# A change to a kernel

A Trainium2 kernel in raw Bass for eight cores. Each change is traced through the code before it is run; then its result is given, and at the end why.

## The inputs

From the reference program:

~~~python
kernel_name = 'mk_decoder_preln_d1_seqx_r8_8c12b9'
~~~

The reference program's inputs, by name, type and shape, before any split over the cores:

~~~text
x: float32 [8, 128, 512]
ctx_4096: float32 [8, 128, 512]
mask_BxSxS2_bk0: bool [8, 128, 128]
L0_attn_Wq: float32 [512, 512]
L0_attn_Wk: float32 [128, 512]
L0_attn_Wv: float32 [128, 512]
L0_attn_Wo: float32 [512, 512]
L0_xattn_position_bias: float32 [32, 128, 128]
L0_xattn_ln_weight: float32 [512]
L0_xattn_w_q: float32 [4096, 512]
L0_xattn_w_k: float32 [4096, 512]
L0_xattn_w_v: float32 [4096, 512]
L0_xattn_w_out: float32 [512, 4096]
L0_ffn_weight: float32 [512, 512]
L0_ffn_bias: float32 [512]
L0_ffn_lora_A: float32 [3, 16, 512]
L0_ffn_lora_B: float32 [3, 512, 16]
L0_ffn_lora_start_indices: int32 [4]
~~~

## The kernel

This version passes the check below. Parts that the changes do not touch are left out, as marked.

~~~python
from contextlib import ExitStack
import concourse.bass as bass
from concourse import mybir
F32 = mybir.dt.float32
F32R = mybir.dt.float32r
U8 = mybir.dt.uint8
I32 = mybir.dt.int32
ALU = mybir.AluOpType
ACT = mybir.ActivationFunctionType
AX = mybir.AxisListType
CORES = 8
P = 128
D = 512
EC = D // P
EPS = 1e-5
# ... lines 16 to 24 stand in the diff
WCOLS = EC * D
RANK = 48
LOW = 64
# ... lines 28 to 37 stand in the diff
C_SINQ, C_COSK, C_SINK = C_COSQ + SD, C_COSQ + 2 * SD, C_COSQ + 3 * SD
NCONST = C_COSQ + 4 * SD
def build(nc, x, ctxt, loads, posbias, mask, lnw, ffn, ffn_bias, lora, starts, consts, out):
    with ExitStack() as ctx:
        def sb(name, shape, dt=F32, scope=ctx):
            return scope.enter_context(nc.sbuf_tensor(name, shape, dt))
        def sem(name):
# ... lines 45 to 52 stand in the diff
        ident, causal = cst[:, C_IDENT:C_IDENT + P], cst[:, C_CAUSAL:C_CAUSAL + P]
        cT = sb("cT", [P, D])
        cTH, cTL = sb("cTH", [P, D], F32R), sb("cTL", [P, D], F32R)
# ... lines 56 to 58 left out
        xTH, xTL = sb("xTH", [P, D], F32R), sb("xTL", [P, D], F32R)
        xT = sb("xT", [P, D])
# ... lines 61 to 71 stand in the diff
        shift = sb("shift", [P, 1])
        rms, mhalf = sb("rms", [P, 1]), sb("mhalf", [P, 1])
        lnw_b, bias_b = sb("lnw_b", [P, D]), sb("bias_b", [P, D])
        mask8 = sb("mask8", [P, P], U8)
        madd, valid = sb("madd", [P, P]), sb("valid", [P, 1])
        lora_in = sb("lora_in", [LROWS, 2 * D + 2])
        la, lb, rowc = lora_in[:, 0:D], lora_in[:, D:2 * D], lora_in[:, 2 * D:2 * D + 2]
# ... lines 79 to 95 stand in the diff
        QT = [sb(f"QT{i}", [P, D], scope=ca) for i in range(2)]
        cP = [sb(f"cP{i}", [P, D], scope=ca) for i in range(2)]
# ... lines 98 to 102 left out
        s_ring = [[sem(f"ring_loaded{i}_half{h}") for h in range(2)] for i in range(RING)]
        s_x, s_const, s_ctx, s_small, s_lora = (sem(n) for n in (
            "x_loaded", "consts_loaded", "ctx_loaded", "small_loaded", "lora_loaded"))
        s_lnw, s_bias, s_mask, s_ffn = (sem(n) for n in ("lnw_loaded", "bias_loaded", "mask_loaded", "ffn_loaded"))
# ... lines 107 to 113 stand in the diff
        half_set, ms_step, rms_ready = sem("half_set"), sem("mean_square"), sem("rms_ready")
        xn_done, x_t = sem("x_normalised"), sem("x_transposed")
# ... lines 116 to 133 stand in the diff
        ones_set, w_sum, f_sum, shift_done, f_shift = (sem(n) for n in (
            "ones_set", "weff_summed", "ffn_column_sums", "shift", "ffn_shifted"))
        def at_least(eng, s, n):
            if n > 0:
                eng.wait_ge(s, n)
        def slot(w):
            i = LOADS.index(w)
            return ring[i % RING], s_ring[i % RING], 16 * (i // RING + 1)
        def blocks(ap, n=GH):
# ... lines 143 to 155 stand in the diff
                    for i in range(n)]
        def cols(heads):
            return slice(heads[0] * P, (heads[-1] + 1) * P)
        def wait_high(eng, w, h):
            eng.wait_ge(w_hi, 2 * SPLITS.index(w) + h + 1)
        def wait_low(eng, w, h):
            n = 2 * SPLITS.index(w) + h + 1
            eng.wait_ge(w_lo_dve, n)
            eng.wait_ge(w_lo_pool, n)
# ... lines 165 to 167 left out
        def chunk(t, e, n=D):
            return t[:, e * n:(e + 1) * n]
        def width(kind):
            return 2 * SKV * SD if kind == "SKV" else D
        def low(eng, e_, w, e, done):
# ... lines 173 to 175 left out
            e_.tensor_tensor(chunk(WL[j % SETS], e, n), chunk(r, e, n), chunk(WH[j % SETS], e, n).bitcast(F32), ALU.subtract)\
              .then_inc(done, 1)
# ... lines 178 to 216 stand in the diff
                sp.dma_start(out[:, c], acc[:, c]).then_inc(s_out, 16)
            sp.wait_ge(s_out, 2 * 16)
        @block.tensor
        def _(pe):
            mm = nc.tensor.matmul
            def transposes(src, dst, n, done):
# ... lines 223 to 244 stand in the diff
                for e in range(EC):
                    if e % 2 == 0:
                        pe.wait_ge(s[e // 2], loaded)
# ... lines 248 to 250 left out
                i.then_inc(done, 1)
            def project(kind, g):
                n = PROJ.index((kind, g))
                if n >= 2:
                    k, h = PROJ[n - 2]
                    if k == "V":
                        pe.wait_ge(v_out, h + 1)
# ... lines 258 to 363 stand in the diff
                    i = mm(bS[g % 2][:, c], QT[g % 2][:, c], KT[:, k], start=True, stop=True)
# ... lines 365 to 372 stand in the diff
                        c = slice(h * P, (h + 1) * P)
                        i = nc.tensor.transpose(b[:, c], cP[g % 2][:, c], ident)
                    i.then_inc(c_t, 1)
            def c_values(g):
                if g == 0:
                    pe.wait_ge(v_out, GROUPS)
# ... lines 379 to 389 left out
            def c_output(g, half):
                H, L = split_of(("O", g))
                heads = range(2 * half, 2 * half + 2)
                n = [n for n, part, *_b in parts(g) if heads[0] in part][0]
# ... lines 394 to 400 stand in the diff
                for h in heads:
                    mm(bOUT[:], chunk(OTL[g % 2], h, P), chunk(H, h), start=False, stop=False)
                wait_low(pe, ("O", g), half)
# ... lines 404 to 409 left out
            for g in range(GROUPS - 2):
# ... lines 411 to 416 left out
                if g:
# ... lines 418 to 423 stand in the diff
            c_output(last - 3, 0)
# ... lines 425 to 443 left out
            for i in range(2):
# ... lines 445 to 454 left out
                pe.wait_ge(weff_lo, EC)
# ... lines 456 to 459 left out
        def _(act):
# ... lines 461 to 482 stand in the diff
                if kind == "Q":
                    at_least(act, c_s, g - 1)
                dst = KT[:, g * D:(g + 1) * D] if kind == "K" else QT[g % 2][:]
# ... lines 486 to 540 stand in the diff
                act.wait_ge(c_max, g + 1)
                for h in range(GH):
                    c = cP[g % 2][:, h * P:(h + 1) * P]
                    i = nc.scalar.activation(c, c, ACT.Exp, bias=cmax[g % 2][:, h:h + 1],
                                             accum_out=csum[g % 2][:, h:h + 1])
                i.then_inc(c_exp, 1)
            def c_out_hi(g):
                at_least(act, c_out, g - 1)
                for n, heads, _t, b in parts(g):
                    act.wait_ge(c_pv, n)
                    copy(OTH[g % 2][:, cols(heads)], b[:, cols(heads)]).then_inc(c_ohi, 1)
# ... lines 552 to 557 stand in the diff
                if g:
# ... lines 559 to 568 left out
            act.wait_ge(weff_done, EC)
# ... lines 570 to 578 stand in the diff
            v = nc.vector
# ... lines 580 to 590 left out
            def values_out(g):
                dve.wait_ge(proj_done, PROJ.index(("V", g)) + 1)
                v.tensor_copy(V[:, g * D:(g + 1) * D], bP[1][:]).then_inc(v_out, 1)
# ... lines 594 to 706 stand in the diff
            stats(1, acc)
# ... lines 708 to 710 left out
            v.tensor_tensor(acc[:], acc[:], row[:], ALU.add).then_inc(hadd, 1)
            dve.wait_ge(rms_ready, 1)
            dve.wait_ge(s_lnw, 16)
# ... lines 714 to 722 stand in the diff
                at_least(dve, c_t, g - 1)
                v.tensor_tensor(cP[g % 2][:], bS[g % 2][:], chunk(pb[g // 4], g % 4), ALU.add).then_inc(c_add, 1)
                dve.wait_ge(c_add, g + 1)
                v.tensor_reduce(cmax[g % 2][:], blocks(cP[g % 2][:]), AX.X, ALU.max, negate=True).then_inc(c_max, 1)
# ... lines 727 to 747 left out
            for g in range(GROUPS - 2):
# ... lines 749 to 754 left out
                if g:
# ... lines 756 to 765 stand in the diff
            c_add_max(last)
# ... lines 767 to 772 left out
            lows("O", 7)
# ... lines 774 to 780 stand in the diff
                v.tensor_tensor(row[:, c], bOUT[:, c], acc[:, c], ALU.add).then_inc(xn_done, 1)
            dve.wait_ge(xn_done, 4)
# ... lines 783 to 802 left out
        def _(pool):
# ... lines 804 to 816 left out
            def lows(kind, g=0):
                for e in range(1, EC, 2):
                    low(pool, g_, (kind, g), e, w_lo_pool)
            def bias_mask(g):
                pool.wait_ge(madd_done, 1)
                pool.wait_ge(s_pb[g // 4], 16)
                c = blocks(chunk(pb[g // 4], g % 4))
                g_.tensor_tensor(c, c, bcast(madd[:], GH), ALU.add).then_inc(bm_done, 1)
            def c_normalise(g):
                pool.wait_ge(c_rv, g + 1)
                c = blocks(cP[g % 2][:])
# ... lines 828 to 863 stand in the diff
            rsqrt(2)
# ... lines 865 to 869 left out
    low, high = 1024 / 4.0, 1024 / 1.0
# ... lines 871 to 888 left out
def kernel(**inputs):
# ... lines 890 to 893 left out
    def on_partitions(wT):
        return wT.reshape(EC, P, -1).transpose(1, 0, 2).reshape(P, -1)
# ... lines 896 to 906 stand in the diff
        "ffn_bias": a["L0_ffn_bias"],
# ... lines 908 to 929 left out
~~~

## The check

Each version is built for the chip and then run in the instruction-level simulator with its race detector on. The run must end, and the outputs must be finite and agree with the reference within bounds. A version can fail by a data race, a semaphore race, a deadlock, NaN or inf, wrong values, a read of memory that it has not written, or a refusal by the build. The simulator fills memory that was never written with NaN and refuses most reads of bytes that still belong to an earlier tile. The race detector takes semaphore waits and drains, with what follows from them, as order. Queue order serves between TensorE's matmuls and transposes, except in the row-tile case below; on another engine it does not order a compute instruction's write after an earlier compute instruction's read, whatever the distance. It also counts as data races, when nothing orders them, two engines on one PSUM bank and 32-partition quadrant, reads included; two matmuls from different row tiles of one tiling mode into one bank and quadrant; and two Pool instructions in which different Q7 cores both read or both write the same 16 partitions, the cores being counted from each operand's start partition. A wait on an engine's compute instruction covers its earlier compute instructions. Most reads of SBUF or PSUM bytes last written under another tensor's name are refused, padding included.

## Change 1, to the kernel above

~~~diff
--- before.py
+++ after.py
@@ -16,9 +16,11 @@
 MASKED = -1e30
 SH, SKV, SD = 32, 8, 16
 GR = SH // SKV
-PARTS = 4
-SROWS = PARTS * SD
-STEPS = 8
+SPAD = 2 * SD
+BLK = 2
+TILES = SKV // BLK
+STEPS = SKV
+WARMERS = 24
 SSCALE = SD ** -0.5
 XH, GH = 32, 4
 GROUPS = XH // GH
@@ -28,10 +30,10 @@
 LROWS = LOW + RANK
 PROJ = [(k, g) for g in range(GROUPS) for k in "KV"] + [("Q", g) for g in range(GROUPS)]
 KQ = [p for p in PROJ if p[0] != "V"]
-LOADS = PROJ[:2] + [("SQ", 0), ("SKV", 0)] + PROJ[2:2 * GROUPS - 2] + [("SO", 0)] + PROJ[2 * GROUPS - 2:2 * GROUPS + 2]
-for _g in range(GROUPS + 2):
-    LOADS = LOADS + [("Q", _g + 2)] * (_g + 2 < GROUPS) + [("O", _g - 2)] * (_g >= 2)
-SPLITS = [w for w in LOADS if w[0] not in "KQ"]
+LOADS = [("SQ", 0), ("SKV", 0)] + PROJ[:2 * GROUPS - 4] + [("SO", 0)] + PROJ[2 * GROUPS - 4:2 * GROUPS + 4]
+for _g in range(GROUPS):
+    LOADS = LOADS + [("O", _g)] + [("Q", _g + 4)] * (_g + 4 < GROUPS)
+SPLITS = [w for w in LOADS if w[0] in ("V", "O")]
 SETS = 3
 RING = 7
 C_IDENT, C_CAUSAL, C_COSQ = 0, P, 2 * P
@@ -45,8 +47,9 @@
             return ctx.enter_context(nc.semaphore(name))
         bank = [ctx.enter_context(nc.psum_tensor(f"bank{i}", [P, D], F32)) for i in range(8)]
         bP, bS, bT, bO, bJ, bW = bank[0:2], bank[2:4], bank[4], bank[5], bank[6], bank[7]
+        bSS = [bank[2], bank[3], bank[6], bank[7]]
         bSUM = bank[3]
-        bOT, bOUT, bL = bank[5], bank[6], (bank[2], bank[3], bank[7], bank[4])
+        bOT, bOUT, bL = bank[5], bank[6], bank[7]
         acc = sb("acc", [P, D])
         row = sb("row", [P, D])
         cst = sb("cst", [P, NCONST])
@@ -61,11 +64,14 @@
         KT = sb("KT", [P, XH * P])
         V = sb("V", [P, XH * P])
         qs = ExitStack()
-        qpad, qT = sb("qpad", [P, SH * SROWS], scope=qs), sb("qT", [P, SH * SROWS], F32R, qs)
+        qpad, qT = sb("qpad", [P, SH * SPAD], scope=qs), sb("qT", [P, SH * SPAD], scope=qs)
         qs.close()
+        ffn_w = sb("ffn_w", [P, WCOLS])
+        wsum = sb("wsum", [P, D])[:]
+        ps = ExitStack()
+        sPT = [sb(f"sPT{i}", [P, D], scope=ps) for i in range(STEPS)]
+        ps.close()
         pb = [sb(f"pb{i}", [P, GROUPS // 2 * D]) for i in range(2)]
-        weff = sb("weff", [P, WCOLS])
-        ffn_w = sb("ffn_w", [P, WCOLS])
         st6 = sb("st6", [P, 18])
         mv = sb("mv", [P, 6])
         veps, rstd = sb("veps", [P, 3]), sb("rstd", [P, 3])
@@ -79,17 +85,17 @@
         lA, lBH, lBL = sb("lA", [LROWS, D], F32R), sb("lBH", [LROWS, D], F32R), sb("lBL", [LROWS, D], F32R)
         st_i, st_f = sb("st_i", [LROWS, 4], I32), sb("st_f", [LROWS, 4])
         cnt, coef = sb("cnt", [LROWS, 5]), sb("coef", [LROWS, 1])
-        ones, wsum = madd, ffn_w[:, 0:D]
+        ones = madd
+        warm = sb("warm", [P, P])
         sa = ExitStack()
-        kpad, kT = sb("kpad", [P, D], scope=sa), sb("kT", [P, D], F32R, sa)
+        kpad, kT = sb("kpad", [P, SKV * SPAD], scope=sa), sb("kT", [P, SKV * SPAD], scope=sa)
         kr = [sb(f"kr{i}", [P, P], scope=sa) for i in range(2)]
-        qr = sb("qr", [P, D], scope=sa)
-        vS = sb("vS", [P, P], scope=sa)
-        sP = [sb(f"sP{i}", [P, D], scope=sa) for i in range(3)]
-        sPT = [sb(f"sPT{i}", [P, D], scope=sa) for i in range(2)]
-        smax = [sb(f"smax{i}", [P, 4], scope=sa) for i in range(3)]
+        qr = [sb(f"qr{i}", [P, D], scope=sa) for i in range(2)]
+        vpad = sb("vpad", [P, SKV * SPAD], scope=sa)
+        sP = [sb(f"sP{i}", [P, D], scope=sa) for i in range(4)]
+        smax = [sb(f"smax{i}", [P, 4], scope=sa) for i in range(4)]
         ssum, srec = sb("ssum", [P, SH], scope=sa), sb("srec", [P, SH], scope=sa)
-        so = sb("so", [P, D], scope=sa)
+        rx, rT, soT = (sb(n, [P, D], scope=sa) for n in ("rx", "rT", "soT"))
         sa.close()
         FH, FL = WH[len(SPLITS) % SETS], WL[len(SPLITS) % SETS]
         ca = ExitStack()
@@ -107,7 +113,7 @@
         s_pb = [sem(f"posbias_loaded{i}") for i in range(2)]
         s_out = sem("out_stored")
         proj_done, kq_out, v_out = (sem(n) for n in ("projected", "kq_evacuated", "v_evacuated"))
-        x_hi, x_lo, x_out = sem("x_high"), sem("x_low"), sem("x_evacuated")
+        x_out = sem("x_evacuated")
         w_hi, w_lo_dve, w_lo_pool = sem("weights_high"), sem("weights_low_dve"), sem("weights_low_pool")
         ctx_hi, ctx_lo = sem("ctx_high"), sem("ctx_low")
         st_done, mv_done, ve_done, rstd_done = (sem(n) for n in ("stats", "moments", "var_eps", "rstd"))
@@ -116,18 +122,19 @@
         hid, hadd = sem("hidden"), sem("hidden_added")
         p_sq, p_skv, q_part, q_rope, k_part, k_rope, v_self = (sem(n) for n in (
             "self_q", "self_kv", "q_part", "q_rope", "k_part", "k_rope", "self_v_evac"))
-        q_zero, q_hi, q_lo, k_hi, k_lo = (sem(n) for n in ("q_zeroed", "q_high", "q_low", "k_high", "k_low"))
+        warm_set, pad_zero = sem("warm_set"), sem("pads_zeroed")
         q_t, k_t, qt_dve, qt_act, kt_out = (sem(n) for n in (
             "q_transposed", "k_transposed", "qT_evac_dve", "qT_evac_act", "kT_evac"))
         s_s, s_add, s_max, s_exp, s_t, s_pt, s_pv = (sem(n) for n in (
             "s_scores", "s_masked", "s_max", "s_exp", "s_transposed", "s_pt_evac", "s_pv"))
-        o_rec, o_norm, p_so, so_add = (sem(n) for n in ("o_recip", "o_norm", "self_out", "self_added"))
+        o_rec, o_rx, o_t, o_rt, o_norm, p_so, so_add = (sem(n) for n in (
+            "o_recip", "o_recip_wide", "o_recip_transposed", "o_recip_evac", "o_norm", "self_out", "self_added"))
         valid_done, madd_done, bm_done = sem("valid_done"), sem("mask_add"), sem("bias_mask")
         c_s, c_add, c_max, c_exp, c_rec, c_rv, c_norm, c_t, c_pt, c_pv, c_ohi, c_olo, c_out = (sem(n) for n in (
             "c_scores", "c_added", "c_max", "c_exp", "c_recip", "c_recip_valid", "c_norm", "c_transposed", "c_pt_evac",
             "c_pv", "c_ohigh", "c_olow", "c_out"))
-        co, co_done, l_zero, l_hi, l_lo, l_mm, l_out, weff_done = (sem(n) for n in (
-            "coef", "lora_scaled", "lora_zeroed", "lora_high", "lora_low", "lora_mm", "lora_evac", "weff_done"))
+        co, co_done, l_zero, l_hi, l_lo, l_mm, weff_done = (sem(n) for n in (
+            "coef", "lora_scaled", "lora_zeroed", "lora_high", "lora_low", "lora_mm", "weff_done"))
         bias_add, f_y, f_o = sem("bias_added"), sem("ffn_mm"), sem("ffn_sum")
         weff_hi, weff_lo = sem("weff_high"), sem("weff_low")
         out_hi, out_lo = sem("out_high"), sem("out_low")
@@ -143,13 +150,6 @@
             return ap.rearrange("p (n t) -> p n t", n=n)
         def bcast(ap, n):
             return ap.unsqueeze(1).to_broadcast([P, n, ap.shape[1]])
-        def heads_of(G, j):
-            kv = 2 * j + G // GR
-            return kv, GR * kv + G % GR
-        def part(t, first, step):
-            return t[:].rearrange("p (n c d) -> p n c d", c=PARTS, d=SD)[:, :, first:first + step + 1:step]
-        def twice(ap, n):
-            return blocks(ap, n).unsqueeze(2).to_broadcast([P, n, 2, SD])
         def parts(g):
             n = 2 if g == GROUPS - 1 else 1
             return [(g + i + 1, range(i * GH // n, (i + 1) * GH // n), (bT, bank[7])[i], (bank[2], bank[0])[i] if n > 1 else bOT)
@@ -178,39 +178,44 @@
         block = ctx.enter_context(nc.Block())
         @block.sync
         def _(sp):
-            sp.dma_start(cT[:], ctxt).then_inc(s_ctx, 16)
+            sp.dma_start(acc[:], x).then_inc(s_x, 16)
+            sp.dma_start(cst[:], consts).then_inc(s_const, 16)
             for i, (kind, g) in enumerate(LOADS):
                 if i >= RING:
                     w = LOADS[i - RING]
-                    if w[0] in "KQ":
+                    if w[0] in ("V", "O"):
+                        wait_low(sp, w, 1)
+                    elif w[0] in ("K", "Q"):
                         sp.wait_ge(proj_done, PROJ.index(w) + 1)
                     else:
-                        wait_low(sp, w, 1)
+                        sp.wait_ge({"SQ": p_sq, "SKV": p_skv, "SO": p_so}[w[0]], 1)
                 r, s, _n = slot((kind, g))
                 src = loads[kind]
-                if kind in "KVQO":
+                if kind in ("K", "V", "Q", "O"):
                     src = src[g]
                 n = src.shape[1] // 2
                 for h in range(2):
                     sp.dma_start(r[:, h * n:(h + 1) * n], src[:, h * n:(h + 1) * n]).then_inc(s[h], 16)
-                if (kind, g) == ("K", 0):
-                    sp.dma_start(acc[:], x).then_inc(s_x, 16)
-                    sp.dma_start(cst[:], consts).then_inc(s_const, 16)
-                if (kind, g) == ("K", 3):
+                if kind == "SKV":
+                    sp.dma_start(cT[:], ctxt).then_inc(s_ctx, 16)
+                if (kind, g) == ("K", 5):
+                    sp.dma_start(lnw_b[:], lnw.partition_broadcast(P)).then_inc(s_lnw, 16)
+                if kind == "SO":
+                    sp.dma_start(mask8[:], mask).then_inc(s_mask, 16)
+                if (kind, g) == ("Q", 0):
+                    sp.wait_ge(s_pv, 1)
+                    sp.dma_start(pb[0][:], posbias[0]).then_inc(s_pb[0], 16)
+                if (kind, g) == ("Q", 2):
                     sp.dma_start(st_i[:], starts.partition_broadcast(LROWS)).then_inc(s_small, 16)
                     sp.dma_start(lora_in[:], lora).then_inc(s_lora, 16)
-                if (kind, g) == ("K", 5):
-                    sp.dma_start(lnw_b[:], lnw.partition_broadcast(P)).then_inc(s_lnw, 16)
+                if (kind, g) == ("O", 0):
+                    sp.wait_ge(s_pv, 2)
+                    sp.dma_start(pb[1][:], posbias[1]).then_inc(s_pb[1], 16)
+                if (kind, g) == ("Q", 4):
+                    sp.wait_ge(s_s, BLK)
+                    sp.dma_start(ffn_w[:], ffn).then_inc(s_ffn, 16)
+                if (kind, g) == ("Q", 6):
                     sp.dma_start(bias_b[:], ffn_bias.partition_broadcast(P)).then_inc(s_bias, 16)
-                if (kind, g) == ("V", 4):
-                    sp.dma_start(mask8[:], mask).then_inc(s_mask, 16)
-                    sp.wait_ge(q_t, GR)
-                    sp.dma_start(pb[0][:], posbias[0]).then_inc(s_pb[0], 16)
-                if (kind, g) == ("Q", 1):
-                    sp.wait_ge(s_s, STEPS)
-                    sp.dma_start(pb[1][:], posbias[1]).then_inc(s_pb[1], 16)
-                if (kind, g) == ("Q", 2):
-                    sp.dma_start(ffn_w[:], ffn).then_inc(s_ffn, 16)
             for i in range(2):
                 c = slice(i * D // 2, (i + 1) * D // 2)
                 sp.wait_ge(f_o, i + 1)
@@ -223,22 +228,28 @@
                 for e in range(n):
                     i = nc.tensor.transpose(dst[:, e * P:(e + 1) * P], src[:, e * P:(e + 1) * P], ident)
                 i.then_inc(done, 1)
-            def split_product(out_ap, w, rows, done):
+            def split_product(out_ap, w, done):
                 H, L = split_of(w)
-                n = width(w[0])
-                aH, aL, high, low = (xTH, xTL, x_hi, x_lo) if rows else (cTH, cTL, ctx_hi, ctx_lo)
-                pe.wait_ge(high, max(rows, 1))
+                pe.wait_ge(ctx_hi, 1)
                 for e in range(EC):
                     if e % 2 == 0:
                         wait_high(pe, w, e // 2)
-                    mm(out_ap, chunk(aH, e, P), chunk(H, e, n), start=e == 0, stop=False)
-                pe.wait_ge(low, max(rows, 1))
+                    mm(out_ap, chunk(cTH, e, P), chunk(H, e), start=e == 0, stop=False)
+                pe.wait_ge(ctx_lo, 1)
                 for e in range(EC):
-                    mm(out_ap, chunk(aL, e, P), chunk(H, e, n), start=False, stop=False)
+                    mm(out_ap, chunk(cTL, e, P), chunk(H, e), start=False, stop=False)
                 for e in range(EC):
                     if e % 2 == 0:
                         wait_low(pe, w, e // 2)
-                    i = mm(out_ap, chunk(aH, e, P), chunk(L, e, n), start=False, stop=e == EC - 1)
+                    i = mm(out_ap, chunk(cTH, e, P), chunk(L, e), start=False, stop=e == EC - 1)
+                i.then_inc(done, 1)
+            def plain_product(out_ap, w, lhsT, done):
+                r, s, loaded = slot(w)
+                n = width(w[0])
+                for e in range(EC):
+                    if e % 2 == 0:
+                        pe.wait_ge(s[e // 2], loaded)
+                    i = mm(out_ap, chunk(lhsT, e, P), chunk(r, e, n), start=e == 0, stop=e == EC - 1)
                 i.then_inc(done, 1)
             def turned_product(out, w, rhs, done):
                 r, s, loaded = slot(w)
@@ -258,106 +269,106 @@
                     else:
                         pe.wait_ge(kq_out, KQ.index((k, h)) + 1)
                 if kind == "V":
-                    split_product(bP[n % 2][:], (kind, g), 0, proj_done)
+                    split_product(bP[n % 2][:], (kind, g), proj_done)
                 elif kind == "K":
                     pe.wait_ge(s_ctx, 16)
                     turned_product(bP[n % 2], (kind, g), cT, proj_done)
                 else:
-                    pe.wait_ge(x_out, 1)
+                    pe.wait_ge(x_out, 2)
                     turned_product(bP[n % 2], (kind, g), xT, proj_done)
             def lora_product(e):
                 pe.wait_ge(l_hi, 2)
                 pe.wait_ge(l_lo, 2)
-                mm(bL[e][:], chunk(lA, e, P), lBH[:], start=True, stop=False)
-                mm(bL[e][:], chunk(lA, e, P), lBL[:], start=False, stop=True).then_inc(l_mm, 1)
-            def self_project():
-                split_product(bW[:], ("SQ", 0), 1, p_sq)
-                split_product(bO[:, 0:2 * P], ("SKV", 0), 1, p_skv)
-            def self_turn_q():
-                pe.wait_ge(q_lo, 1)
-                pe.wait_ge(x_lo, 1)
-                for r, b in enumerate((bS[0], bS[1], bT, bJ)):
-                    transposes(qpad[:, r * D:(r + 1) * D], b, 4, q_t)
-            def self_turn_k():
-                pe.wait_ge(k_lo, 1)
-                pe.wait_ge(q_part, 3)
-                transposes(kpad, bW, 4, k_t)
-            def s_scores(G):
-                rows, r = slice(SROWS * (G // GR), SROWS * (G // GR + 1)), G % GR
-                if G == 0:
+                if e == 0:
+                    pe.wait_ge(so_add, 1)
+                at_least(pe, weff_done, e)
+                mm(bL[:], chunk(lA, e, P), lBH[:], start=True, stop=False)
+                mm(bL[:], chunk(lA, e, P), lBL[:], start=False, stop=True).then_inc(l_mm, 1)
+            def self_turn():
+                pe.wait_ge(q_rope, 1)
+                for i in range(2):
+                    transposes(qpad[:, i * D:(i + 1) * D], bS[i], 4, q_t)
+                pe.wait_ge(k_rope, 1)
+                transposes(kpad, bJ, BLK, k_t)
+            def s_scores(b):
+                if b == 0:
+                    pe.wait_ge(qt_dve, 1)
+                    pe.wait_ge(qt_act, 1)
                     pe.wait_ge(kt_out, 1)
-                if G < 4:
-                    pe.wait_ge((qt_dve, qt_act)[r // 2], r % 2 + 1)
-                at_least(pe, s_add, G - 1)
-                for j in range(4):
-                    c = slice(j * P, (j + 1) * P)
-                    i = mm(bS[G % 2][:, c], chunk(qT, r)[rows, c], kT[rows, c], start=True, stop=True)
+                    pe.wait_ge(q_part, 3)
+                else:
+                    pe.wait_ge(s_add, TILES * b)
+                for r in range(GR):
+                    for j in range(TILES):
+                        rows = slice(SPAD * j, SPAD * (j + 1))
+                        i = mm(bSS[j][:, r * P:(r + 1) * P], chunk(qT, BLK * r + b, P)[rows], chunk(kT, b, P)[rows],
+                               start=True, stop=True)
                 i.then_inc(s_s, 1)
             def s_probs_t(G):
                 pe.wait_ge(s_exp, G + 1)
-                if G == 0:
-                    pe.wait_ge(qt_act, 1)
                 at_least(pe, s_pt, G)
-                transposes(sP[G % 3], bT, 4, s_t)
-            def s_values(G):
-                pe.wait_ge(s_pt, G + 1)
-                if G == 0:
-                    pe.wait_ge(v_self, 1)
+                transposes(sP[G % 4], bT, 4, s_t)
+            def s_values(b):
+                pe.wait_ge(s_pt, TILES * (b + 1))
+                if b == 0:
+                    pe.wait_ge(v_self, BLK)
                     pe.wait_ge(k_part, 3)
-                for j in range(4):
-                    kv, head = heads_of(G, j)
-                    i = mm(bO[:, head * SD:(head + 1) * SD], sPT[G % 2][:, j * P:(j + 1) * P],
-                           vS[:, kv * SD:(kv + 1) * SD], start=True, stop=True)
+                for j in range(TILES):
+                    G = TILES * b + j
+                    i = mm(bO[SPAD * j:SPAD * (j + 1), :], vpad[:, G * SPAD:(G + 1) * SPAD], sPT[G][:],
+                           start=b == 0, stop=b == BLK - 1)
                 i.then_inc(s_pv, 1)
-            def self_output():
-                pe.wait_ge(kt_out, 1)
-                split_product(bW[:], ("SO", 0), 2, p_so)
-            project("K", 0)
+            def self_turn_sums():
+                pe.wait_ge(o_rx, 1)
+                pe.wait_ge(s_add, STEPS)
+                transposes(rx, bJ, GR, o_t)
+            pe.wait_ge(warm_set, 1)
+            for _i in range(WARMERS):
+                mm(bW[:, 0:P], warm[:], warm[:], start=True, stop=True)
             pe.wait_ge(s_const, 16)
             pe.wait_ge(xn_done, 1)
             transposes(row, bJ, EC, x_t)
+            pe.wait_ge(x_out, 1)
+            plain_product(bW[:], ("SQ", 0), xT, p_sq)
+            plain_product(bO[:, 0:2 * P], ("SKV", 0), xT, p_skv)
+            project("K", 0)
+            self_turn()
+            s_scores(0)
             project("V", 0)
-            self_project()
             project("K", 1)
+            s_probs_t(0)
             project("V", 1)
-            self_turn_q()
-            self_turn_k()
+            s_probs_t(1)
             project("K", 2)
-            s_scores(0)
             s_scores(1)
+            s_probs_t(2)
             project("V", 2)
-            for G in range(STEPS):
-                if G + 2 < STEPS:
-                    s_scores(G + 2)
-                s_probs_t(G)
-                if G:
-                    s_values(G - 1)
-                if G < STEPS - 1:
-                    project(*PROJ[6 + G])
-            s_values(STEPS - 1)
+            s_probs_t(3)
+            s_values(0)
+            project("K", 3)
+            s_probs_t(4)
+            project("V", 3)
+            s_probs_t(5)
+            project("K", 4)
+            s_probs_t(6)
+            project("V", 4)
+            s_probs_t(7)
+            project("K", 5)
+            s_values(1)
+            self_turn_sums()
+            project("V", 5)
+            pe.wait_ge(o_norm, 1)
+            plain_product(bW[:], ("SO", 0), soT, p_so)
+            project("K", 6)
             project("V", 6)
-            pe.wait_ge(o_norm, 1)
-            pe.wait_ge(qt_act, 2)
-            transposes(so, bJ, EC, x_t)
-            pe.wait_ge(s_add, STEPS)
-            lora_product(0)
-            lora_product(1)
-            self_output()
+            pe.wait_ge(xn_done, 2)
+            transposes(row, bJ, EC, x_t)
             project("K", 7)
             project("V", 7)
-            pe.wait_ge(xn_done, 2)
-            pe.wait_ge(x_lo, 2)
-            transposes(row, bJ, EC, x_t)
-            pe.wait_ge(so_add, 1)
-            pe.wait_ge(s_pt, STEPS)
-            lora_product(2)
             project("Q", 0)
             project("Q", 1)
-            lora_product(3)
             def c_scores(g):
                 pe.wait_ge(kq_out, GROUPS + g + 1)
-                if g < 2:
-                    pe.wait_ge(l_out, g + 1)
                 at_least(pe, c_add, g - 1)
                 for h in range(GH):
                     c, k = slice(h * P, (h + 1) * P), slice((GH * g + h) * P, (GH * g + h + 1) * P)
@@ -365,8 +376,8 @@
                 i.then_inc(c_s, 1)
             def c_probs_t(g):
                 pe.wait_ge(c_norm, g + 1)
-                if g == 0:
-                    pe.wait_ge(l_out, EC)
+                if g == GROUPS - 1:
+                    pe.wait_ge(weff_done, EC)
                 at_least(pe, c_pt, g)
                 for _n, heads, b, _v in parts(g):
                     for h in heads:
@@ -394,7 +405,7 @@
                 pe.wait_ge(c_ohi, n)
                 wait_high(pe, ("O", g), half)
                 if (g, half) == (0, 0):
-                    pe.wait_ge(x_out, 1)
+                    pe.wait_ge(x_out, 2)
                 for h in heads:
                     mm(bOUT[:], chunk(OTH[g % 2], h, P), chunk(H, h), start=(g, h) == (0, 0), stop=False)
                 pe.wait_ge(c_olo, n)
@@ -418,6 +429,7 @@
                     c_values(g - 1)
                 if g >= 2:
                     c_output(g - 2, 1)
+                    lora_product(g - 2)
             last = GROUPS - 1
             c_probs_t(last - 2)
             c_scores(last)
@@ -461,22 +473,20 @@
             def copy(dst, src):
                 return nc.scalar.activation(dst, src, ACT.Copy)
             def high(kind, g=0):
-                j, n = SPLITS.index((kind, g)), 2 * width(kind)
+                j, n = SPLITS.index((kind, g)), 2 * D
                 r, s, loaded = slot((kind, g))
                 if j >= SETS:
                     k, h = SPLITS[j - SETS]
                     if k == "O":
                         act.wait_ge(c_out, h + 1)
-                    elif k in "KVQ":
+                    else:
                         act.wait_ge(proj_done, PROJ.index((k, h)) + 1)
-                    else:
-                        act.wait_ge({"SQ": p_sq, "SKV": p_skv, "SO": p_so}[k], 1)
                 for i in range(2):
                     act.wait_ge(s[i], loaded)
                     copy(chunk(WH[j % SETS], i, n), chunk(r, i, n)).then_inc(w_hi, 1)
-            def rows_high(n):
+            def rows_out(n):
                 act.wait_ge(x_t, n)
-                copy(xTH[:], bJ[:]).then_inc(x_hi, 1)
+                copy(xT[:], bJ[:]).then_inc(x_out, 1)
             def turned_out(kind, g):
                 n = PROJ.index((kind, g))
                 act.wait_ge(proj_done, n + 1)
@@ -486,55 +496,44 @@
                 copy(dst, bP[n % 2][:]).then_inc(kq_out, 1)
             def s_exps(G):
                 act.wait_ge(s_max, G + 1)
-                for j in range(4):
-                    _kv, head = heads_of(G, j)
-                    c = sP[G % 3][:, j * P:(j + 1) * P]
-                    i = nc.scalar.activation(c, c, ACT.Exp, bias=smax[G % 3][:, j:j + 1],
-                                             accum_out=ssum[:, head:head + 1])
+                for r in range(GR):
+                    c, k = sP[G % 4][:, r * P:(r + 1) * P], SKV * r + BLK * (G % TILES) + G // TILES
+                    i = nc.scalar.activation(c, c, ACT.Exp, bias=smax[G % 4][:, r:r + 1], accum_out=ssum[:, k:k + 1])
                 i.then_inc(s_exp, 1)
+            rows_out(1)
             act.wait_ge(s_ctx, 16)
             copy(cTH[:], cT[:]).then_inc(ctx_hi, 1)
+            turned_out("K", 0)
+            act.wait_ge(q_t, 2)
+            copy(qT[:, D:2 * D], bS[1][:]).then_inc(qt_act, 1)
+            act.wait_ge(k_t, 1)
+            copy(kT[:], bJ[:, 0:SKV * SPAD]).then_inc(kt_out, 1)
             high("V", 0)
-            turned_out("K", 0)
-            rows_high(1)
-            high("SQ")
-            high("SKV")
+            s_exps(0)
             high("V", 1)
-            act.wait_ge(q_rope, 1)
-            act.wait_ge(q_zero, 1)
-            copy(part(qpad, 0, 2).bitcast(F32R), twice(qr[:], SH)).then_inc(q_hi, 1)
+            s_exps(1)
             turned_out("K", 1)
-            act.wait_ge(k_rope, 1)
-            copy(part(kpad, 0, 1).bitcast(F32R), twice(kr[0][:], SKV)).then_inc(k_hi, 1)
-            for i, b in enumerate((bT, bJ)):
-                act.wait_ge(q_t, i + 3)
-                copy(qT[:, (i + 2) * D:(i + 3) * D], b[:]).then_inc(qt_act, 1)
-            act.wait_ge(k_t, 1)
-            copy(kT[:], bW[:]).then_inc(kt_out, 1)
+            s_exps(2)
             high("V", 2)
+            s_exps(3)
             turned_out("K", 2)
-            s_exps(0)
-            for G in range(STEPS):
-                if G % 2 and G > 1:
-                    turned_out("K", 3 + G // 2)
-                if G + 1 < STEPS:
-                    s_exps(G + 1)
-                if G == 0:
-                    turned_out("K", 3)
-                if G == STEPS - 2:
-                    act.wait_ge(s_lora, 16)
-                    copy(lA[:], la).then_inc(l_hi, 1)
-                    act.wait_ge(co_done, 1)
-                    copy(lBH[:], lb).then_inc(l_hi, 1)
-                if G == STEPS - 1:
-                    high("SO")
-                if G % 2 == 0:
-                    high("V", 3 + G // 2)
-            rows_high(2)
+            s_exps(4)
+            high("V", 3)
+            s_exps(5)
+            turned_out("K", 3)
+            s_exps(6)
+            high("V", 4)
+            s_exps(7)
+            turned_out("K", 4)
+            high("V", 5)
+            act.wait_ge(o_t, 1)
+            copy(rT[:], bJ[:]).then_inc(o_rt, 1)
+            turned_out("K", 5)
+            high("V", 6)
+            turned_out("K", 6)
             high("V", 7)
+            rows_out(2)
             turned_out("K", 7)
-            act.wait_ge(x_t, 3)
-            copy(xT[:], bJ[:]).then_inc(x_out, 1)
             turned_out("Q", 0)
             turned_out("Q", 1)
             def c_exps(g):
@@ -552,6 +551,11 @@
             highs = [(), (), (("O", 1),), (("O", 2),), (("O", 3), ("O", 4)), (("O", 5),)]
             for g in range(GROUPS - 2):
                 c_exps(g)
+                if g == 0:
+                    act.wait_ge(s_lora, 16)
+                    copy(lA[:], la).then_inc(l_hi, 1)
+                    act.wait_ge(co_done, 1)
+                    copy(lBH[:], lb).then_inc(l_hi, 1)
                 if g == 1:
                     high("O", 0)
                 turned_out("Q", g + 2)
@@ -570,9 +574,9 @@
             act.wait_ge(c_out, GROUPS - 2)
             for i in range(2):
                 c = slice(2 * i * D, 2 * (i + 1) * D)
-                copy(FH[:, c], weff[:, c]).then_inc(weff_hi, 1)
+                copy(FH[:, c], ffn_w[:, c]).then_inc(weff_hi, 1)
             for i, b in enumerate((bT, bank[7])):
-                act.wait_ge(x_t, 4 + i)
+                act.wait_ge(x_t, 3 + i)
                 copy(xTH[:, 2 * i * P:2 * (i + 1) * P], b[:, 0:2 * P]).then_inc(out_hi, 1)
         @block.vector
         def _(dve):
@@ -594,113 +598,91 @@
             def lows(kind, g=0):
                 for e in range(0, EC, 2):
                     low(dve, v, (kind, g), e, w_lo_dve)
-            def self_q_out(i):
-                dve.wait_ge(q_t, i + 1)
-                v.tensor_copy(qT[:, i * D:(i + 1) * D], bS[i][:]).then_inc(qt_dve, 1)
             def s_mask_max(G):
-                dve.wait_ge(s_s, G + 1)
-                at_least(dve, s_t, G - 2)
-                v.scalar_tensor_tensor(out=blocks(sP[G % 3][:]), in0=blocks(bS[G % 2][:]), scalar=SSCALE,
-                                       in1=bcast(causal, 4), op0=ALU.mult, op1=ALU.add).then_inc(s_add, 1)
+                dve.wait_ge(s_s, G // TILES + 1)
+                at_least(dve, s_t, G - 3)
+                v.scalar_tensor_tensor(out=blocks(sP[G % 4][:]), in0=blocks(bSS[G % TILES][:]), scalar=SSCALE,
+                                       in1=bcast(causal, GR), op0=ALU.mult, op1=ALU.add).then_inc(s_add, 1)
                 dve.wait_ge(s_add, G + 1)
-                v.tensor_reduce(smax[G % 3][:], blocks(sP[G % 3][:]), AX.X, ALU.max, negate=True).then_inc(s_max, 1)
+                v.tensor_reduce(smax[G % 4][:], blocks(sP[G % 4][:]), AX.X, ALU.max, negate=True).then_inc(s_max, 1)
             def s_probs_out(G):
                 dve.wait_ge(s_t, G + 1)
-                at_least(dve, s_pv, G - 1)
-                v.tensor_copy(sPT[G % 2][:], bT[:]).then_inc(s_pt, 1)
-            def rows_low(n):
-                dve.wait_ge(x_hi, n)
-                v.tensor_tensor(xTL[:], bJ[:], xTH[:].bitcast(F32), ALU.subtract).then_inc(x_lo, 1)
-            def lora_out(e):
-                dve.wait_ge(l_mm, e + 1)
-                v.tensor_copy(chunk(weff, e), bL[e][:]).then_inc(l_out, 1)
-            dve.wait_ge(ctx_hi, 1)
-            v.tensor_tensor(cTL[:], cT[:], cTH[:].bitcast(F32), ALU.subtract).then_inc(ctx_lo, 1)
+                v.tensor_copy(sPT[G][:], bT[:]).then_inc(s_pt, 1)
+            v.memset(warm[:], 0.0).then_inc(warm_set, 1)
             dve.wait_ge(s_x, 16)
             stats(0, acc)
             moments(0)
             normalise(0).then_inc(xn_done, 1)
-            lows("V", 0)
-            rows_low(1)
-            lows("SQ")
-            values_out(0)
-            lows("SKV")
             h2 = SD // 2
             cosq, sinq, cosk, sink = (cst[:, c:c + SD] for c in (C_COSQ, C_SINQ, C_COSK, C_SINK))
             def over(ap):
                 return ap.unsqueeze(1).unsqueeze(1).to_broadcast([P, GR, SKV, ap.shape[1]])
             q = bW[:].rearrange("p (k r d) -> p r k d", k=SKV, r=GR)
-            q0, q1 = (t[:].rearrange("p (r k d) -> p r k d", k=SKV, r=GR) for t in (qr, so))
+            q0, q1 = (t[:].rearrange("p (r k d) -> p r k d", k=SKV, r=GR) for t in qr)
             dve.wait_ge(s_const, 16)
             dve.wait_ge(p_sq, 1)
             v.tensor_tensor(q0, q, over(cosq), ALU.mult).then_inc(q_part, 1)
             v.tensor_tensor(q1[:, :, :, 0:h2], q[:, :, :, h2:SD], over(sinq[:, 0:h2]), ALU.mult).then_inc(q_part, 1)
             v.tensor_tensor(q1[:, :, :, h2:SD], q[:, :, :, 0:h2], over(sinq[:, h2:SD]), ALU.mult).then_inc(q_part, 1)
             dve.wait_ge(q_part, 3)
-            v.tensor_tensor(qr[:], qr[:], so[:], ALU.add).then_inc(q_rope, 1)
-            lows("V", 1)
+            dve.wait_ge(pad_zero, 1)
+            v.tensor_tensor(blocks(qpad[:], SH)[:, :, 0:SD], blocks(qr[0][:], SH), blocks(qr[1][:], SH), ALU.add)\
+             .then_inc(q_rope, 1)
             k, k0, k1 = blocks(bO[:, 0:P], SKV), blocks(kr[0][:], SKV), blocks(kr[1][:], SKV)
             dve.wait_ge(p_skv, 1)
             v.tensor_tensor(k0, k, bcast(cosk, SKV), ALU.mult).then_inc(k_part, 1)
             v.tensor_tensor(k1[:, :, 0:h2], k[:, :, h2:SD], bcast(sink[:, 0:h2], SKV), ALU.mult).then_inc(k_part, 1)
             v.tensor_tensor(k1[:, :, h2:SD], k[:, :, 0:h2], bcast(sink[:, h2:SD], SKV), ALU.mult).then_inc(k_part, 1)
             dve.wait_ge(k_part, 3)
-            v.tensor_tensor(kr[0][:], kr[0][:], kr[1][:], ALU.add).then_inc(k_rope, 1)
-            dve.wait_ge(q_hi, 1)
-            ql, kh = blocks(qpad[:], SH), part(kpad, 0, 1)
-            v.tensor_tensor(ql[:, :, SD:2 * SD], blocks(qr[:], SH), ql[:, :, 0:SD], ALU.subtract).then_inc(q_lo, 1)
-            dve.wait_ge(k_hi, 1)
-            v.tensor_tensor(part(kpad, 2, 1), twice(kr[0][:], SKV), kh, ALU.subtract).then_inc(k_lo, 1)
-            v.tensor_copy(vS[:], bO[:, P:2 * P]).then_inc(v_self, 1)
-            self_q_out(0)
-            self_q_out(1)
+            dve.wait_ge(pad_zero, 2)
+            v.tensor_tensor(blocks(kpad[:], SKV)[:, :, 0:SD], k0, k1, ALU.add).then_inc(k_rope, 1)
+            dve.wait_ge(pad_zero, 3)
+            for b in range(BLK):
+                v.tensor_copy(blocks(vpad[:, b * P:(b + 1) * P], TILES)[:, :, b * SD:(b + 1) * SD],
+                              blocks(bO[:, P + b * TILES * SD:P + (b + 1) * TILES * SD], TILES)).then_inc(v_self, 1)
+            dve.wait_ge(ctx_hi, 1)
+            v.tensor_tensor(cTL[:], cT[:], cTH[:].bitcast(F32), ALU.subtract).then_inc(ctx_lo, 1)
+            dve.wait_ge(q_t, 1)
+            v.tensor_copy(qT[:, 0:D], bS[0][:]).then_inc(qt_dve, 1)
+            s_mask_max(0)
+            lows("V", 0)
+            s_mask_max(1)
+            s_mask_max(2)
+            s_mask_max(3)
+            values_out(0)
+            lows("V", 1)
+            s_probs_out(0)
             values_out(1)
+            s_probs_out(1)
             lows("V", 2)
-            s_mask_max(0)
-            s_mask_max(1)
-            for G in range(STEPS):
-                if G + 2 < STEPS:
-                    s_mask_max(G + 2)
-                s_probs_out(G)
-                if G % 2 == 0:
-                    values_out(2 + G // 2)
-                if G == STEPS - 3:
-                    dve.wait_ge(s_small, 16)
-                    dve.wait_ge(s_lora, 16)
-                    v.tensor_copy(st_f[:], st_i[:]).then_inc(co, 1)
-                    dve.wait_ge(co, 1)
-                    v.tensor_scalar(cnt[:, 0:4], st_f[:], rowc[:, 0:1], None, ALU.is_le).then_inc(co, 1)
-                    dve.wait_ge(co, 2)
-                    v.tensor_reduce(cnt[:, 4:5], cnt[:, 0:4], AX.X, ALU.add).then_inc(co, 1)
-                    dve.wait_ge(co, 3)
-                    v.tensor_scalar(coef[:], cnt[:, 4:5], rowc[:, 1:2], None, ALU.is_equal).then_inc(co, 1)
-                    dve.wait_ge(co, 4)
-                    v.tensor_scalar(lb, lb, coef[:, 0:1], None, ALU.mult).then_inc(co_done, 1)
-                if G == STEPS - 2:
-                    dve.wait_ge(l_hi, 1)
-                    v.tensor_tensor(lA[LOW:LROWS], la[LOW:LROWS], lA[LOW:LROWS].bitcast(F32), ALU.subtract).then_inc(l_lo, 1)
-                    dve.wait_ge(l_hi, 2)
-                    dve.wait_ge(l_zero, 1)
-                    v.tensor_tensor(lBL[0:RANK], lb[0:RANK], lBH[0:RANK].bitcast(F32), ALU.subtract).then_inc(l_lo, 1)
-                if G == STEPS - 1:
-                    dve.wait_ge(s_exp, STEPS)
-                    v.reciprocal(srec[:], ssum[:]).then_inc(o_rec, 1)
-                    dve.wait_ge(o_rec, 1)
-                    dve.wait_ge(s_pv, STEPS)
-                    v.tensor_tensor(blocks(so[:], SH), blocks(bO[:], SH), srec[:].unsqueeze(2).to_broadcast([P, SH, SD]),
-                                    ALU.mult).then_inc(o_norm, 1)
-                    lows("SO")
-                if G % 2 == 0:
-                    lows("V", 3 + G // 2)
-                if G == 2:
-                    dve.wait_ge(s_mask, 16)
-                    v.tensor_reduce(valid[:], mask8[:], AX.X, ALU.max).then_inc(valid_done, 1)
-                    v.tensor_scalar(madd[:], mask8[:], 1.0, -MASKED, ALU.subtract, ALU.mult).then_inc(madd_done, 1)
-            rows_low(2)
-            values_out(6)
-            lora_out(0)
-            lora_out(1)
-            lows("V", 7)
+            s_mask_max(4)
+            s_probs_out(2)
+            s_mask_max(5)
+            values_out(2)
+            s_probs_out(3)
+            s_mask_max(6)
+            lows("V", 3)
+            s_probs_out(4)
+            s_mask_max(7)
+            values_out(3)
+            s_probs_out(5)
+            lows("V", 4)
+            s_probs_out(6)
+            values_out(4)
+            s_probs_out(7)
+            dve.wait_ge(s_exp, STEPS)
+            v.reciprocal(srec[:], ssum[:]).then_inc(o_rec, 1)
+            dve.wait_ge(o_rec, 1)
+            v.tensor_copy(blocks(rx[:], SH), srec[:].unsqueeze(2).to_broadcast([P, SH, SD])).then_inc(o_rx, 1)
+            lows("V", 5)
+            dve.wait_ge(s_pv, BLK)
+            dve.wait_ge(o_rt, 1)
+            v.tensor_tensor(soT[:], bO[:], rT[:], ALU.mult).then_inc(o_norm, 1)
+            values_out(5)
+            dve.wait_ge(s_mask, 16)
+            v.tensor_reduce(valid[:], mask8[:], AX.X, ALU.max).then_inc(valid_done, 1)
+            v.tensor_scalar(madd[:], mask8[:], 1.0, -MASKED, ALU.subtract, ALU.mult).then_inc(madd_done, 1)
+            lows("V", 6)
             dve.wait_ge(p_so, 1)
             v.tensor_tensor(acc[:], bW[:], acc[:], ALU.add).then_inc(so_add, 1)
             dve.wait_ge(so_add, 1)
@@ -714,9 +696,26 @@
             dve.wait_ge(hadd, 1)
             v.scalar_tensor_tensor(out=row[:], in0=row[:], scalar=rms[:, 0:1], in1=lnw_b[:],
                                    op0=ALU.mult, op1=ALU.mult).then_inc(xn_done, 1)
+            values_out(6)
+            lows("V", 7)
             values_out(7)
-            lora_out(2)
-            lora_out(3)
+            def lora_parts():
+                dve.wait_ge(s_small, 16)
+                dve.wait_ge(s_lora, 16)
+                v.tensor_copy(st_f[:], st_i[:]).then_inc(co, 1)
+                dve.wait_ge(co, 1)
+                v.tensor_scalar(cnt[:, 0:4], st_f[:], rowc[:, 0:1], None, ALU.is_le).then_inc(co, 1)
+                dve.wait_ge(co, 2)
+                v.tensor_reduce(cnt[:, 4:5], cnt[:, 0:4], AX.X, ALU.add).then_inc(co, 1)
+                dve.wait_ge(co, 3)
+                v.tensor_scalar(coef[:], cnt[:, 4:5], rowc[:, 1:2], None, ALU.is_equal).then_inc(co, 1)
+                dve.wait_ge(co, 4)
+                v.tensor_scalar(lb, lb, coef[:, 0:1], None, ALU.mult).then_inc(co_done, 1)
+                dve.wait_ge(l_hi, 1)
+                v.tensor_tensor(lA[LOW:LROWS], la[LOW:LROWS], lA[LOW:LROWS].bitcast(F32), ALU.subtract).then_inc(l_lo, 1)
+                dve.wait_ge(l_hi, 2)
+                dve.wait_ge(l_zero, 1)
+                v.tensor_tensor(lBL[0:RANK], lb[0:RANK], lBH[0:RANK].bitcast(F32), ALU.subtract).then_inc(l_lo, 1)
             def c_add_max(g):
                 dve.wait_ge(c_s, g + 1)
                 dve.wait_ge(bm_done, g + 1)
@@ -756,10 +755,13 @@
                     c_out_lo(g - 1)
                 for w in late[g]:
                     lows(*w)
-                if 1 <= g <= EC:
-                    e = g - 1
+                if g == 0:
+                    lora_parts()
+                if g >= 2:
+                    e = g - 2
                     dve.wait_ge(s_ffn, 16)
-                    v.tensor_tensor(chunk(weff, e), chunk(weff, e), chunk(ffn_w, e), ALU.add).then_inc(weff_done, 1)
+                    dve.wait_ge(l_mm, e + 1)
+                    v.tensor_tensor(chunk(ffn_w, e), bL[:], chunk(ffn_w, e), ALU.add).then_inc(weff_done, 1)
             last = GROUPS - 1
             c_probs_out(last - 2)
             c_reciprocal(last - 1)
@@ -774,7 +776,7 @@
             c_out_lo(last)
             for e in range(EC):
                 dve.wait_ge(weff_hi, e // 2 + 1)
-                v.tensor_tensor(chunk(FL, e), chunk(weff, e), chunk(FH, e).bitcast(F32), ALU.subtract).then_inc(weff_lo, 1)
+                v.tensor_tensor(chunk(FL, e), chunk(ffn_w, e), chunk(FH, e).bitcast(F32), ALU.subtract).then_inc(weff_lo, 1)
             dve.wait_ge(c_out, GROUPS)
             for i in range(2):
                 c = slice(i * D // 2, (i + 1) * D // 2)
@@ -828,36 +830,36 @@
                 g_.tensor_tensor(c, c, crec[g % 2][:].unsqueeze(2).to_broadcast([P, GH, P]), ALU.mult)\
                   .then_inc(c_norm, 1)
             g_.memset(mhalf[:], -0.5).then_inc(half_set, 1)
-            g_.memset(qpad[:], 0.0).then_inc(q_zero, 1)
-            g_.memset(lBL[:].bitcast(F32), 0.0).then_inc(l_zero, 1)
+            for t in (qpad, kpad, vpad):
+                g_.memset(t[:], 0.0).then_inc(pad_zero, 1)
             pool.wait_ge(half_set, 1)
             rsqrt(0)
-            for w in SPLITS[:SPLITS.index(("O", 0))]:
-                lows(*w)
-                if w in (("V", 4), ("V", 5)):
-                    bias_mask(2 * (w[1] - 4))
-                    bias_mask(2 * (w[1] - 4) + 1)
+            g_.memset(lBL[:].bitcast(F32), 0.0).then_inc(l_zero, 1)
+            for g in range(GROUPS - 1):
+                lows("V", g)
             rsqrt(1)
             rms_factor()
-            bias_mask(GROUPS // 2)
+            lows("V", GROUPS - 1)
+            for g in range(GROUPS // 2):
+                bias_mask(g)
             early = [(), (), (), (), (), (("O", 4),), (), ()]
             late = [(), (("O", 0),), (("O", 1),), (("O", 2),), (("O", 3),), (("O", 5),), (), (("O", 6), ("O", 7))]
             for g in range(GROUPS):
                 for w in early[g]:
                     lows(*w)
                 c_normalise(g)
-                if g + GROUPS // 2 + 1 < GROUPS:
-                    bias_mask(g + GROUPS // 2 + 1)
-                if g == GROUPS // 2 - 1:
+                if GROUPS // 2 <= g + 2 < GROUPS:
+                    bias_mask(g + 2)
+                if g == GROUPS - 2:
                     pool.wait_ge(bm_done, GROUPS)
                     g_.memset(ones[:], 1.0).then_inc(ones_set, 1)
                 for w in late[g]:
                     lows(*w)
-                if EC <= g + 1 < 2 * EC - 1:
-                    e = g + 2 - EC
+                if EC < g + 1 < 2 * EC:
+                    e = g + 1 - EC
                     pool.wait_ge(weff_done, e + 1)
                     at_least(pool, w_sum, e - 1)
-                    g_.tensor_tensor(wsum, chunk(weff, 0) if e == 1 else wsum, chunk(weff, e), ALU.add).then_inc(w_sum, 1)
+                    g_.tensor_tensor(wsum, chunk(ffn_w, 0) if e == 1 else wsum, chunk(ffn_w, e), ALU.add).then_inc(w_sum, 1)
             pool.wait_ge(s_bias, 16)
             pool.wait_ge(xn_done, 4)
             g_.tensor_tensor(acc[:], row[:], bias_b[:], ALU.add).then_inc(bias_add, 1)
@@ -896,11 +898,12 @@
     def groups(w):
         return np.stack([on_partitions(w[g * D:(g + 1) * D].T) for g in range(GROUPS)])
     w_out = a["L0_xattn_w_out"].T.reshape(GROUPS, GH, P, D).transpose(0, 2, 1, 3).reshape(GROUPS, P, WCOLS)
+    w_so = a["L0_attn_Wo"].T.reshape(BLK, TILES, GR, SD, D).transpose(1, 0, 3, 2, 4).reshape(P, WCOLS)
     kv = np.concatenate([a["L0_attn_Wk"].T, a["L0_attn_Wv"].T], axis=1)
     shared = {
         "wK": groups(a["L0_xattn_w_k"]), "wV": groups(a["L0_xattn_w_v"]), "wQ": groups(a["L0_xattn_w_q"]),
         "wO": w_out,
-        "wSQ": on_partitions(a["L0_attn_Wq"].T), "wSKV": on_partitions(kv), "wSO": on_partitions(a["L0_attn_Wo"].T),
+        "wSQ": on_partitions(a["L0_attn_Wq"].T), "wSKV": on_partitions(kv), "wSO": w_so,
         "posbias": a["L0_xattn_position_bias"].reshape(2, XH // 2, P, P).transpose(0, 2, 1, 3).reshape(2, P, -1),
         "lnw": a["L0_xattn_ln_weight"],
         "ffn": on_partitions(a["L0_ffn_weight"].T),
~~~

### Trace

1. Hunks in order.
 - Constants: SPAD=32, BLK=2, TILES=4, STEPS=8; LOADS starts with SQ and SKV; SPLITS holds only V and O.
 - Buffers: bSS = banks 2, 3, 6, 7; bL = bank 7; qpad and qT [P,1024]; sPT ×8 and ffn_w/wsum moved before pb; weff gone; kpad, kT and vpad [P,256]; rx, rT, soT; warm.
 - Semaphores: warm_set, pad_zero, o_rx, o_t, o_rt added; x_hi, x_lo, q_hi, l_out and others removed.
 - sync: new DMA order and gates for pb and ffn_w.
 - tensor: plain_product, self_turn, row-tiled s_scores, column-tiled s_values, lora_product inside the c loop.
 - scalar, vector, gpsimd: reordered; weff folded into ffn_w.
 - host: w_so permuted.

2. Aliasing. `qs.close()` frees qpad/qT, 8 KiB per partition, before ffn_w (8 KiB) is allocated, so ffn_w overlays both. wsum (2 KiB) is allocated before `ps`, so it has its own bytes. The eight sPT tiles (16 KiB) are overlaid by pb[0] (tiles 0-3) and pb[1] (tiles 4-7), 8 KiB each. The gates are `sp.wait_ge(s_pv, 1)` before pb[0] and `s_pv, 2` before pb[1]. s_values(0) reads sPT 0-3 and s_values(1) reads 4-7; each increments s_pv. Those gates fit. For ffn_w the gate is `s_s >= BLK` = 2, after s_scores(1), the last reader of qT; qpad's readers, the transposes, precede on the same engine. The writes of qT precede s_scores(0) through qt_dve and qt_act.

3. Does sync deadlock on the ring? Indices: SQ0, SKV1, K0 2, V0 3, K1 4, V1 5, K2 6, then V2 7 waits p_sq, K3 8 waits p_skv, V3 9 waits proj_done for K0, K4 10 waits lows of V0, V4, K5, V5, then SO 14 waits K2, K6 15 waits V2. PROJ[:12] is K0..V5; PROJ[12:20] is K6,V6,K7,V7,Q0..Q3. SO at 14 reuses slot 0. K6 15, V6 16 (K3), K7 17 (V3), V7 18 (K4), Q0 19 (V4), Q1 20 (K5), Q2 21 (slot of SO: no, item 14), waiting p_so. Q0's load at 19 is followed by `s_pv,1`, reached without later loads. Q2 waits p_so, which needs only SO and items up to V5. O0 at 23 waits index 16, V6. Then pb[1] waits s_pv 2, already earlier on tensor. Q4 at 24 waits K7. No cycle appears.

4. Tensor, scalar and vector order. Tensor: warmers, transpose, SQ, SKV, K0 (needs s_ctx), self_turn. Scalar: rows_out(1), ctx high, turned_out K0, qT copy, kT copy, high V0, s_exps(0). Vector: warm, stats, RoPE, vpad, cTL, qT copy, s_mask_max(0). s_scores(0) follows kt_out and is met. Tensor V0 needs high V0 and lows V0: scalar issues high V0 before s_exps(0); vector issues lows after s_mask_max(0), which needs only s_s 1. K1: bP[0] needs kq_out 1, done. s_probs_t(0) needs s_exp 1. V1 (n=3) needs v_out 1 (vector values_out(0), before lows V1) and s_pt for the next transposes. s_probs_t(1) needs s_pt 1. Vector has s_probs_out(0), values_out(1), s_probs_out(1), lows V2. values_out(1) needs V1, before s_probs_t(1) on tensor: agrees. K2, s_scores(1): `s_add >= 4`, done by s_mask_max(3). s_exps(1..3) on scalar: s_exps(2) sits after turned_out K1, K1 complete. s_probs_t(2) needs s_exp 3.

5. Ring of four sP: `at_least(dve, s_t, G - 3)`; G=4 waits s_t 1, the transpose of sP[0], and that read is finished. smax[0] is rewritten at G=4 after s_exps(0), implied by s_t 1 which waited s_exp 1. Vector s_mask_max(5) after s_probs_out(2) waits s_t 2. values_out(2) needs V2, whose highs come before s_exps(3) on scalar and after s_exps(2): s_exps(2) needs s_max 3. s_exps(3), turned_out K2 (tensor K2 done before V2), s_exps(4) needs s_max 5. Fine. s_mask_max(6) waits s_t 3; s_mask_max(7) waits s_t 4; each met before by tensor order. s_probs_t(4) needs s_exp 5. V3 needs high V3 after s_exps(4), and lows V3 after s_mask_max(6): s_s 2 only. s_probs_t(5) after V3: s_exp 6, s_max 6. s_probs_t(7) needs s_exp 8, s_max 8. Vector: s_probs_out(4), s_mask_max(7), values_out(3), s_probs_out(5): met.

6. PSUM conflict in s_scores. Tiles j use rows 32j and banks 2, 3, 6, 7: four distinct banks, one per row tile, so row tiles never share a bank. Per bank, reads by s_mask_max precede s_scores(1) by `s_add >= 4`. Before s_scores(0): bank 2/3 were read by qT copies (qt_dve, qt_act), bank 6 by kT copy (kt_out) and by bJ's rows_out(1), bank 7 by RoPE (q_part 3). All waited for. Concurrent writes into bank j by tensor with vector reading bank j' are separated since one s_s fires after all eight matmuls, and vector waits it.

7. Does the row tile of s_scores collide with full-array neighbours? The earlier writers of banks 2 and 3 are transposes, completed before evacuation. transposes(kpad, bJ, BLK) covers two blocks of 128, matching 256 columns. After s_scores(1), self_turn_sums writes bJ (bank 6) after `s_add >= STEPS`. SO writes bW (bank 7) then, covered too. c_scores on bS[0] and bS[1] rely on the same wait.

8. Values. Head placement: qr is ordered (r,k); qpad position n = 8r+k has 32 columns, chunk 128 holds four k. Chunk BLK*r+b holds kv 4b..4b+3, tile j is kv = 4b+j, row offset 32j. kT chunk b, rows 32j is kv 4b+j. G = 4b+j = kv. ssum column `SKV*r + BLK*(G%TILES) + G//TILES` = 8r + 2j + b. vpad block G has 32 columns; for b=0 SD columns at 0, for b=1 at 16, so bO rows 32j+16b+d, column r*128+q. Accumulating b=0 with zeros in the other half, then b=1, is right. rx column 16*(8r+2j+b)+d, chunk r row 32j+16b+d: matches bO. w_so: reshape (b, j, r, d, D) with head = 4*kv + r, kv = 4b+j; transposed to (j,b,d,r,D), giving partition 32j+16b+d and chunk r. It matches.

9. bO accumulation. s_values(0) uses start=True per column tile, quadrant j, and the PSUM page says zero regions are bank × quadrant; groups stay open between s_values(0) and (1), and nothing else writes bank 5 until c_values. bO previously held SKV in columns 0-255, read by k_part 3 and v_self 2, both waited. The lhsT is [128,32] with output at partition 32j, a legal column tile. Vector's soT waits s_pv 2 and o_rt.

10. Are pads zeroed for NaN? kpad, qpad, vpad memsets in order, pad_zero 1, 2, 3 waited. All 16 pad lanes are zero in both operands. Pool runs three instructions with the same partitions and no shared reads or different cores.

11. fp32 operands: qT and kT are F32 with F32 writes by copies; xT is F32; plain_product on fp32 ring slots as turned_product already does. xT rewritten in rows_out(2): its previous readers are SQ and SKV, covered by x_t 2, a later tensor increment. row rewritten by normalise before x_t(1): the hidden write follows so_add, later on the chain from p_so.

12. bT and bJ later. self_turn_sums → rT copied (o_rt) → soT (o_norm) → tensor waits o_norm. transposes(row, bJ) second waits xn_done 2; rT copy is behind o_norm, waited. c_probs_t writes bT: first use at g=0 lost `l_out`, with `at_least(pe, c_pt, 0)`. bT's last reader is s_probs_out(7), s_pt 8, and s_values(1) waited `s_pt >= 8`. Closed. c_scores(0) on bank 2: s_add 8 waited. c_values on bOT, bank 5: soT's read covered by o_norm; c_output's bOUT, bank 6: x_out 2.

13. bL, bank 7. lora_product(0): so_add 1 covers bW reads; l_hi and l_lo 2. Later e waits weff_done e, covering the vector read of bL. Scalar issues l_hi at g=0, vector's lora_parts at g=0 give co_done and l_lo; tensor needs them at g=2. Vector at g≥2 waits l_mm g-1, and g runs to 5, so e=0..3. c_probs_t(last) uses bank 7 and waits weff_done 4. Scalar c_exps(0) precedes l_hi; lora_parts waits co_done only within itself then l_hi 2; scalar waits co_done which precedes. No cycle.

14. Dependency of `s_small`/`s_lora` DMA: after Q2's loads, waiting p_so. ones = madd written by pool at g=6 after bm_done 8 on the same engine. wsum: pool at g=4,5,6 waits weff_done 2, 3, 4. ffn_w is written in place by vector; pool reads chunk 0 at weff_done≥2. f_sum's use of wsum after w_sum is unprinted. bias_mask issue at g=2..5 gives indices 4..7; before, 0..3. c_add_max(g) needs bm_done g+1, g=4 issued after c_normalise(2): ahead of need. pb[1] index 4 gate s_pb[1], loaded after O0's load.

15. SBUF space: qs 16→... formerly 4*32*64*4 = 32+... falls: qpad was 8 KiB, now 4 KiB each. sPT's 16 KiB are overlaid by pb, weff's 8 KiB freed, wsum 2 KiB added: `sa` loses sP, gains vpad, rx, rT, soT, qr, which overlay `ca`. Correction of step 2: ps.close() rewinds to sPT's base, consistent. The old sa held kpad, kT 4, kr 1, qr 2, vS .5, sP 6, sPT 4, so 2 = 19.5 KiB; the new holds 1+1+1+4+1+8+6 = 22 KiB, a maximum against `ca` whose total is partly unprinted. ca holds QT 4, cP 4 and further tiles, overlaying.

16. ca's first writers against sa's readers: QT[0] is written by scalar turned_out Q0, after tensor's Q0, which follows o_norm and p_so. QT[0..1] cover kpad, kT, kr, part of qr; their readers finished on tensor/vector before o_norm, and Q0's proj_done implies it. soT's reader is SO, earlier on tensor. rx's reader is self_turn_sums. srec and ssum are read before o_rx. cP's vector writes follow.

17. FH and FL: `WH[len(SPLITS) % SETS]`, len = 16, 16%3 = 1. Set 1 was last used by j=13 (O5); j=15 is set 0, j=14 set 2. Scalar waits `c_out >= GROUPS - 2` = 6, so O5 is done: O5 is the sixth. Previously len was 19, 19%3 = 1, same relation.
 Highs: high O0 is j=8, set 2, waits SPLITS[5] = V5 projection. Split order in LOADS is V0..V7, O0..O7. Pool lows V7 after rsqrt(1): tensor V7 comes after xn_done 2, which needs rms from pool; rsqrt(1) needs so_add only. lows V6 precede rsqrt(1); scalar's high V6 follows turned_out K5, and V6 is after SO on tensor. high V6 is set 0 and waits V3; fine.

18. s_x_t wait: rows_out(2) precedes turned_out K7, and K7 on tensor follows the transposes; values_out(6) on vector follows hidden; tensor V7 (n=15) needs v_out 7, K7 needs kq_out 7: turned_out K6 before high V7. high V7 (set 1) waits V4. Fine.

19. Forecast: every traced order, bank, overlay and index closed. The riskiest new access is the row-tiled s_scores into four banks, closed by `bSS[j]` being distinct per row tile with `pe.wait_ge(s_add, TILES * b)`. Residual risk lies in unprinted lines of `ca` and the builder's space. The forecast is a pass.

Verdict before the run: it passes the check (chance of passing: 70 in 100).

### Result

The version passed the check. It also gave the right result on a Trainium2 chip.

## Why change 1 passed

A near version deadlocked:

~~~text
DeadlockException: Deadlock detected!
simulate(): machine quiescent with 11 timeline(s) still parked — deadlock:
  Core 0: ACT is stuck at I-1465 (Activation, kernel.py:474): x_transposed (Sem143) is 4 and must be >= 5. Everything found on this core that adds to it has run; PE I-1184 (Matmult, kernel.py:229) is the last in program order.
  Core 0: PL is stuck at I-1982 (TensorTensor, kernel.py:809): var_eps (Sem137) is 2 and must be >= 3. DVE I-1832 (TensorScalarPtr, kernel.py:590) would add 1, but comes 2 instructions after I-1828, where DVE is stuck.
[cut]
~~~

From that version to this one:

~~~diff
--- before.py
+++ after.py
@@ -577,5 +577,5 @@
                 copy(FH[:, c], ffn_w[:, c]).then_inc(weff_hi, 1)
             for i, b in enumerate((bT, bank[7])):
-                act.wait_ge(x_t, 4 + i)
+                act.wait_ge(x_t, 3 + i)
                 copy(xTH[:, 2 * i * P:2 * (i + 1) * P], b[:, 0:2 * P]).then_inc(out_hi, 1)
         @block.vector
~~~

The fragile place is the running count of `x_transposed`. The old kernel raised it three times before the last pair: for the first `row`, for `transposes(so, bJ, EC, x_t)` and for the second `row`. So its final copies waited for `4 + i`, values 4 and 5.

The change removes the transpose of `so`. The self-attention output is now built already turned as `soT`, and the only extra turn, `self_turn_sums`, adds to `o_t`. Two increments precede the last pair, so the semaphore ends at 4, and `act.wait_ge(x_t, 3 + i)` asks for 3 and 4.

The near version kept `4 + i`. Its message shows the result: ACT is stuck where `x_transposed` "is 4 and must be >= 5", and everything that adds to it has run, PE I-1184 being the last. For i = 0 the wait at 4 passes; for i = 1 nothing can supply 5. The second `out_hi` is never given. DVE is likely stuck on it at I-1828 (that line is cut), and Pool waits for `var_eps` behind DVE.

The rule comes from the message and the code: a wait needs a count that the program's increments can reach. In the old kernel the third early increment protected the same line.

The trace in hindsight. No step decided it: step 18 treats only `rows_out(2)`, and no step recounts the last pair against `3 + i`.
- Step 3, "SO 14 waits K2, K6 15 waits V2" and the next five: SO waits V2's lows, then K6 to Q1 wait K3, V3, K4, V4, K5, V5. No cycle results.
- Step 5, "s_s 2 only": `s_mask_max(6)` also waits `s_t` 3.
- Step 6, "all eight matmuls": GR × TILES is 16.
- Step 10, "kpad, qpad, vpad memsets in order": the loop is `for t in (qpad, kpad, vpad)`, so `pad_zero` 1 is qpad and 2 is kpad, as the vector waits need.
- Step 13, "waits co_done only within itself": `lora_parts` adds to `co_done`; ACT waits for it.
- Step 15, "`sa` loses sP": it loses sPT, vS and so; sP grows from 3 to 4, and qr, already there, from 1 to 2.

Left-out lines carry step 15's total and step 17's "rsqrt(1) needs so_add only". The pass settles the space doubt.

To carry over. When a change drops or moves one increment of a counting semaphore, recount every later absolute wait on it, up to the kernel's last use, against the increments that remain.
